# A change to a kernel

A Trainium2 kernel in raw Bass. Each change is traced through the code before it is run; then its result is given, and at the end why.

## The inputs

From the reference program:

~~~python
kernel_name = 'mk_xattn_ffn_d4_seqx_r8_f9d2dc'
~~~

The reference program's inputs, by name, type and shape:

~~~text
x: float32 [16, 128, 256]
ctx_2048: float32 [16, 128, 256]
fside_S2_0: float32 [128]
mask_SxS2_bc0: bool [128, 128]
mask_BxS2_bk0: bool [16, 128]
L0_xattn_Wq: float32 [256, 256]
L0_xattn_bq: float32 [256]
L0_xattn_Wk: float32 [64, 256]
L0_xattn_bk: float32 [64]
L0_xattn_Wv: float32 [64, 256]
L0_xattn_bv: float32 [64]
L0_xattn_Wo: float32 [256, 256]
L0_xattn_bo: float32 [256]
L0_ffn_w_gate: float32 [1024, 256]
L0_ffn_w_up: float32 [1024, 256]
L0_ffn_w_down: float32 [256, 1024]
L1_xattn_k: float32 [16, 256]
L1_ffn_w_norm: float32 [256]
L1_ffn_w_router: float32 [256, 32]
L1_ffn_w_gate: float32 [32, 256, 176]
L1_ffn_w_up: float32 [32, 256, 176]
L1_ffn_w_down: float32 [32, 176, 256]
L1_ffn_sw_gate: float32 [256, 704]
L1_ffn_sw_up: float32 [256, 704]
L1_ffn_sw_down: float32 [704, 256]
L1_ffn_w_shared_gate: float32 [256, 1]
L2_xattn_Wq: float32 [256, 256]
L2_xattn_Wk: float32 [64, 256]
L2_xattn_Wv: float32 [64, 256]
L2_xattn_Wfc: float32 [256, 256]
L2_xattn_bfc: float32 [256]
L2_ffn_Wr: float32 [16, 256]
L2_ffn_bias: float32 [16]
L2_ffn_Wg: float32 [16, 256, 128]
L2_ffn_Wu: float32 [16, 256, 128]
L2_ffn_Wd: float32 [16, 128, 256]
L2_ffn_sWg: float32 [256, 128]
L2_ffn_sWu: float32 [256, 128]
L2_ffn_sWd: float32 [128, 256]
L3_ffn_gate_kernel: float32 [256, 8]
L3_ffn_wi_0: float32 [8, 256, 256]
L3_ffn_wi_1: float32 [8, 256, 256]
L3_ffn_wo: float32 [8, 256, 256]
~~~

## The kernel

This version passes the check below. Parts that the changes do not touch are left out, as marked.

~~~python
from contextlib import ExitStack, contextmanager
import numpy as np
import concourse.bass as bass
from concourse import mybir
P = 128
B = 16
T = B * P
D = 256
KC = D // P
H, HD = 32, 8
G = 8
R = H // G
# ... lines 13 to 53 left out
def after(t, n):
    return not isinstance(t, int) or t >= n
def ahead(t, n, total=B):
    return not isinstance(t, int) or t + n < total
EPS_Q = float(np.float32(1e-5))
FF = 1024
# ... lines 60 to 64 left out
class Core:
    def __init__(self, nc, ctx, dram):
# ... lines 67 to 85 left out
        self.identb = self.sb("identb", [P, P], BF16)
        self.head_of_row = self.sb("head_of_row", [P, R])
# ... lines 88 to 91 left out
        self.ctxT = self.sb("ctxT_all", [P, KC, B, P], F32, self.early)
# ... lines 93 to 129 left out
def load_inputs(core):
    nc, dram = core.nc, core.dram
    with core.stage() as st:
        const = core.sem("load_const", st)
        x_in = [core.sem(f"x_in{n}", st) for n in range(B // X_PART)]
        band = core.sb("load_band", [P, 4, R], F32, st)
# ... lines 136 to 143 left out
        def _(pool):
            pool.memset(core.minus_half[:, :], -0.5).then_inc(const, 1)
            pool.memset(core.ident[:, :], 0.0).then_inc(const, 1)
            pool.memset(core.identb[:, :], 0.0).then_inc(const, 1)
            pool.wait_ge(const, 3)
            for m in (core.ident, core.identb):
# ... lines 150 to 153 left out
            pool.affine_select(out=band[:, :, :].rearrange("p g r -> p (g r)"), in_=band[:, :, :].rearrange("p g r -> p (g r)"), compare_op=ALU.is_ge, fill=0.0, base=0,
                               pattern=[[-HD, P // HD]], channel_multiplier=1).then_inc(const, 1)
            pool.wait_ge(const, 7)
            pool.affine_select(out=band[:, :, :].rearrange("p g r -> p (g r)"), in_=band[:, :, :].rearrange("p g r -> p (g r)"), compare_op=ALU.is_ge, fill=0.0, base=HD - 1,
                               pattern=[[HD, P // HD]], channel_multiplier=-1).then_inc(const, 1)
        @block.vector
        def _(dve):
# ... lines 161 to 164 left out
            dve.tensor_copy(core.same_block[:, :].rearrange("p (h i) -> p h i", i=HD),
                            band[:, :, :].rearrange("p g r -> p (g r)").unsqueeze(2).broadcast_to([P, P // HD, HD]))
            dve.drain()
            for rows, width in ((core.head_of_row, HD), (core.odd_head_of_row, 16)):
# ... lines 169 to 174 left out
def load_ahead(core, sp):
    for n, key in enumerate(("l0f_wg", "l0f_wu", "l0f_wd")):
        sp.dma_start(core.ffn_raw[n][:, :], core.dram[key]).then_inc(core.ffn_in[n], 16)
    sp.dma_start(core.had[:, :], core.dram["had"]).then_inc(core.had_in, 16)
    for c in range(KC):
        sp.dma_start(core.ctxT[:, c, :, :], core.dram["ctxT"][:, :, c, :].rearrange("b p t -> p b t"))\
# ... lines 181 to 183 left out
def hold_experts(core, name, ctx):
    E, FE = EXPERTS[name]
    FCH = min(FE, P)
    core.experts[name] = (core.sb(f"{name}_w_gu_all", [P, E * KC * 2 * FE], F32, ctx),
                          core.sb(f"{name}_w_d_all", [FCH, E * (FE // FCH) * D], F32, ctx))
def load_experts(core, sp, name):
    w_gu_all, w_d_all = core.experts[name]
    E = EXPERTS[name][0]
# ... lines 192 to 194 left out
def gqa_attention(core, name, w, masked):
    nc, dram = core.nc, core.dram
    with core.stage() as st:
# ... lines 198 to 201 left out
        wq, wk, wo = (sb(n, [P, KC, D]) for n in ("wq", "wk", "wo"))
        wv = sb("wv", [P, KC, G * HD])
        bias_o = sb("bias_o", [P, D])
        if masked:
            bias_q, bias_k = sb("bias_q", [P, KC]), sb("bias_k", [P, KC])
            bias_v = sb("bias_v", [P, G * HD])
            pad_u8, pair_u8 = sb("pad_u8", [P, T], U8), sb("pair_u8", [P, P], U8)
            pad_neg, pair_neg = sb("pad_neg", [P, T], BF16), sb("pair_neg", [P, P], BF16)
            mask = [sb(f"mask{u}", [P, P], BF16) for u in range(2)]
        ctxT = [sb(f"ctxT{u}", [P, KC, P]) for u in range(2)]
        xn = sb("xn", [P, D])
        xnT = sb("xnT", [P, KC, P])
        qT, kT = [sb(f"qT{u}", [P, KC, P]) for u in range(2)], sb("kT", [P, KC, P])
        k_head = [sb(f"k_head{u}", [P, KC, R, P]) for u in range(2)]
        v_aug = [sb(f"v_aug{u}", [P, G, 32]) for u in range(2)]
        neg_max = sb("neg_max", [P, 4, R])
        prob = [sb(f"prob{s}", [P, W4]) for s in range(8)]
        probT = [sb(f"probT{s}", [P, W4]) for s in range(8)]
        o_sb = [sb(f"o_sb{c}", [P, W4]) for c in range(2)]
        recip = sb("recip", [P, R, 4])
        attn = [sb(f"attn{u}", [P, D]) for u in range(2)]
        attnT = sb("attnT", [P, KC, P])
        y_sb = sb("y_sb", [P, D])
        ps_s = [core.ps(f"{name}_ps_s{s}", [P, W4], F32, st) for s in range(4)]
# ... lines 226 to 236 stand in the diff
        rstd_done = sem("rstd_done")
        block = st.enter_context(nc.Block())
        @block.sync
        def _(sp):
            def load_ctx(b, u):
                sp.dma_start(ctxT[u][:, :, :], dram["ctxT"][bass.ds(b, 1)].rearrange("a p c t -> p (a c) t"))\
                  .then_inc(ctx_in[u], 16)
            load_ctx(0, 0)
            for buf, key in ((wq, "wq"), (wk, "wk"), (wv, "wv"), (wo, "wo")):
                sp.dma_start(buf[:, :, :], dram[w[key]]).then_inc(w_in, 16)
            sp.dma_start(bias_o[:, :], dram[w["bo"]].partition_broadcast(P)).then_inc(w_in, 16)
            if masked:
                sp.dma_start(bias_q[:, :], dram[w["bq"]]).then_inc(w_in, 16)
                sp.dma_start(bias_k[:, :], dram[w["bk"]]).then_inc(w_in, 16)
                sp.dma_start(bias_v[:, :], dram[w["bv"]].partition_broadcast(P)).then_inc(w_in, 16)
                sp.dma_start(pair_u8[:, :], dram["pair_mask"]).then_inc(w_in, 16)
                sp.dma_start(pad_u8[:, :], dram["pad_mask"].partition_broadcast(P)).then_inc(w_in, 16)
            load_ctx(1, 1)
            if masked:
                load_ahead(core, sp)
            with sp.Fori(0, (B - 2) // 2) as i:
                for u in range(2):
                    sp.wait_ge(v_put, i * 2 + u + 1)
                    load_ctx(i * 2 + u + 2, u)
            if not masked:
                load_experts(core, sp, "l2f")
        @block.gpsimd
        def _(pool):
            all_rstd(pool, core, rstd_done)
            for u in range(2):
                pool.memset(v_aug[u][:, :, :], 0.0).then_inc(const_done, 1)
            pool.wait_ge(const_done, 2)
            for u in range(2):
                pool.memset(v_aug[u][:, :, HD], 1.0).then_inc(const_done, 1)
            if masked:
                pool.wait_ge(w_in, 16 * n_loads)
                pool.tensor_scalar(pair_neg[:, :], pair_u8[:, :], NEG, 1.0, ALU.mult, ALU.mult)
                pool.tensor_scalar(pad_neg[:, :], pad_u8[:, :], NEG, 1.0, ALU.mult, ALU.mult)
                pool.drain()
            def spread(b, u):
                if after(b, 2):
                    pool.wait_ge(s_put, b * G - G)
# ... lines 279 to 285 stand in the diff
                                       core.head_of_row[:, :].unsqueeze(2).broadcast_to([P, R, P]), ALU.mult)\
                        .then_inc(k_spread, 1)
            over_tiles(pool, spread)
        @block.vector
        def _(dve):
            def xn_of(b):
                if after(b, 1):
                    dve.wait_ge(xnT_put, b)
# ... lines 294 to 300 stand in the diff
                    dve.tensor_tensor(v_aug[u][:, :, 0:HD], psv, bias_v[:, :].rearrange("p (g d) -> p g d", g=G),
                                      ALU.add).then_inc(v_done, 1)
                else:
                    dve.tensor_copy(v_aug[u][:, :, 0:HD], psv).then_inc(v_done, 1)
            def find_max(b, c, j):
                n = b * G + 4 * c + j
                dve.wait_ge(s_put, n + 1)
                dve.tensor_reduce(neg_max[:, j, :], ps_s[j][:, :].rearrange("p (r k) -> p r k", r=R),
                                  AX.X, ALU.max, negate=True).then_inc(max_done, 1)
            def copy_probT(b, c, j):
                n = b * G + 4 * c + j
                dve.wait_ge(t_put, n + 1)
                if after(b, 1) and j == 0:
                    dve.wait_ge(pv_put, b * 2 + c - 1)
                dve.tensor_copy(probT[4 * c + j][:, :], ps_t[j % 2][:, :]).then_inc(t_done, 1)
            def weigh(b, u, c):
                dve.wait_ge(r_put, b * 2 + c + 1)
                o = ps_o[:, :].rearrange("p (r g e) -> p r g e", r=R, g=4)
                dve.reciprocal(recip[:, :, :], o[:, :, :, HD])
                dve.drain()
                if c == 0 and after(b, 2):
                    dve.wait_ge(a_put, b - 1)
                dve.tensor_tensor(attn[u][:, c * P:c * P + P].rearrange("p (g r d) -> p r g d", g=4, r=R),
                                  o[:, :, :, 0:HD], recip[:, :, :].unsqueeze(3).broadcast_to([P, R, 4, HD]),
                                  ALU.mult).then_inc(attn_done, 1)
            def add_to_x(b):
                dve.wait_ge(y_put, b + 1)
                dve.tensor_tensor(y_sb[:, :], ps_io[:, D:2 * D], bias_o[:, :], ALU.add).then_inc(y_read, 1)
                dve.drain()
# ... lines 330 to 365 stand in the diff
        def _(act):
# ... lines 367 to 389 stand in the diff
                if after(b, 1):
                    act.wait_ge(t_put, n - 7)
                for r in range(R):
                    last = act.activation(prob[4 * c + j][:, r * P:r * P + P], ps_s[j][:, r * P:r * P + P], ACT.Exp,
                                          bias=neg_max[:, j, r:r + 1])
                last.then_inc(exp_done, 1)
            def copy_o(b, c):
                act.wait_ge(pv_put, b * 2 + c + 1)
# ... lines 398 to 431 stand in the diff
                pe.wait_ge(xn_done, b + 1)
# ... lines 433 to 466 stand in the diff
                        pe.wait_ge(exp_done, b * G + 4 * c + j - 3)
                    pe.matmul(ps_s[j][:, :], qT[u][rows, c, :], k_head[u][rows, c, :, :].rearrange("p r k -> p (r k)"),
                              start=not masked, stop=True).then_inc(s_put, 1)
            def turn_prob(b, c, j):
                n = b * G + 4 * c + j
                pe.wait_ge(exp_done, n + 1)
                if c or j >= 2 or after(b, 1):
                    pe.wait_ge(t_done, n - 1)
                for r in range(R):
                    last = pe.transpose(ps_t[j % 2][:, r * P:r * P + P], prob[4 * c + j][:, r * P:r * P + P],
                                        core.ident[:, :])
                last.then_inc(t_put, 1)
            def weigh_values(b, c, u):
                pe.wait_ge(t_done, b * G + 4 * c + 4)
                if c == 0:
                    pe.wait_ge(v_done, b + 1)
                if c or after(b, 1):
                    pe.wait_ge(attn_done, b * 2 + c)
                for j in range(4):
                    last = pe.matmul(ps_o[32 * j:32 * j + 32, :], v_aug[u][:, 4 * c + j, :], probT[4 * c + j][:, :],
                                     start=True, stop=True)
                last.then_inc(pv_put, 1)
            def turn_o(b, c):
                pe.wait_ge(o_done, b * 2 + c + 1)
                for r in range(R):
                    last = pe.transpose(ps_o[:, r * P:r * P + P], o_sb[c][:, r * P:r * P + P], core.ident[:, :])
                last.then_inc(r_put, 1)
            def turn_attn(b, u):
# ... lines 495 to 502 stand in the diff
            def project_out(b):
                pe.wait_ge(a_done, b + 1)
                for c in range(KC):
# ... lines 506 to 545 stand in the diff
            project_out(B - 1)
def channel_attention(core, name):
    nc, dram = core.nc, core.dram
    CH, CD = 8, 16
    with core.stage() as st:
        def sb(n, shape, dt=F32):
            return core.sb(f"{name}_{n}", shape, dt, st)
        def sem(n):
            return core.sem(f"{name}_{n}", st)
        ctxT = [sb(f"ctxT{u}", [P, KC, P]) for u in range(2)]
        ctx = [sb(f"ctx{u}", [P, D]) for u in range(2)]
        xn = [sb(f"xn{u}", [P, D]) for u in range(2)]
        q_head = [sb(f"q_head{u}", [P, 2, D]) for u in range(2)]
        v_aug = [sb(f"v_aug{u}", [P, KC, CH, 32]) for u in range(2)]
        neg_max = sb("neg_max", [P, 4, 2])
# ... lines 561 to 565 left out
        ps_s = [core.ps(f"{name}_ps_s{s}", [P, W4], F32, st) for s in range(4)]
# ... lines 567 to 569 left out
        (const_done, xn_done, q_spread, v_done, s_put, max_done, exp_done, t_put, t_done_v, t_done_a, pv_put, o_done,
         r_put, attn_done, a_put, x_done) = (sem(n) for n in (
             "const_done", "xn_done", "q_spread", "v_done", "s_put", "max_done", "exp_done", "t_put",
             "t_done_v", "t_done_a", "pv_put", "o_done", "r_put", "attn_done", "a_put", "x_done"))
        ctx_in = [sem(f"ctx_in{u}") for u in range(2)]
        rstd_done = sem("rstd_done")
        block = st.enter_context(nc.Block())
        def ctx_loaded(eng, b, u):
            eng.wait_ge(ctx_in[u], (b - u) * 16 + 32)
        @block.sync
        def _(sp):
            def load_ctx(b, u):
                sp.dma_start(ctxT[u][:, :, :], dram["ctxT"][bass.ds(b, 1)].rearrange("a p c t -> p (a c) t"))\
                  .then_inc(ctx_in[u], 16)
                sp.dma_start(ctx[u][:, :], dram["ctx"][bass.ds(b, 1)].rearrange("a p d -> p (a d)"))\
                  .then_inc(ctx_in[u], 16)
            load_ctx(0, 0)
            load_ctx(1, 1)
            with sp.Fori(0, (B - 2) // 2) as i:
                for u in range(2):
                    sp.wait_ge(s_put, i * (2 * CH) + (u + 1) * CH)
                    sp.wait_ge(v_done, i * 2 + u + 1)
# ... lines 592 to 594 left out
        def _(pool):
            all_rstd(pool, core, rstd_done)
            for u in range(2):
                pool.memset(v_aug[u][:, :, :, :], 0.0).then_inc(const_done, 1)
            pool.wait_ge(const_done, 2)
            for u in range(2):
                pool.memset(v_aug[u][:, :, :, CD], 1.0).then_inc(const_done, 1)
            def spread(b, u):
                pool.wait_ge(xn_done, b + 1)
                if after(b, 2):
                    pool.wait_ge(s_put, b * CH - CH)
                pool.tensor_tensor(q_head[u][:, :, :], xn[u][:, :].unsqueeze(1).broadcast_to([P, 2, D]),
                                   core.odd_head_of_row[:, :].unsqueeze(2).broadcast_to([P, 2, D]), ALU.mult)\
# ... lines 608 to 610 left out
        def _(dve):
            def xn_of(b, u):
                if after(b, 2):
                    dve.wait_ge(q_spread, b - 1)
                normalise(dve, core, xn[u][:, :], b).then_inc(xn_done, 1)
            def find_max(b, c, j):
                dve.wait_ge(s_put, b * CH + 4 * c + j + 1)
                dve.tensor_reduce(neg_max[:, j, :], ps_s[j][:, :].rearrange("p (r k) -> p r k", r=2),
                                  AX.X, ALU.max, negate=True).then_inc(max_done, 1)
            def copy_probT(b, c, j):
                dve.wait_ge(t_put, b * CH + 4 * c + j + 1)
                if after(b, 1):
                    dve.wait_ge(pv_put, b * 2 + c - 1)
                dve.tensor_copy(probT[4 * c + j][:, :], ps_t[j % 2][:, :]).then_inc(t_done_v, 1)
            def weigh(b, u, c):
                dve.wait_ge(r_put, b * 2 + c + 1)
                o = ps_o[:, :].rearrange("p (m h e) -> p m h e", m=2, h=4)
                dve.reciprocal(recip[:, :, :], o[:, :, :, CD])
                dve.drain()
                if c == 0 and after(b, 2):
                    dve.wait_ge(a_put, b - 1)
                out = attn[u][:, :, :].rearrange("p m (h two d) -> p m h two d", two=2, d=CD)
                dve.tensor_tensor(out[:, :, :, c, :], o[:, :, :, 0:CD],
                                  recip[:, :, :].unsqueeze(3).broadcast_to([P, 2, 4, CD]), ALU.mult).then_inc(attn_done, 1)
            def add_to_x(b):
                dve.wait_ge(a_put, b + 1)
                dve.tensor_tensor(core.xt(b), core.xt(b), ps_out[:, :], ALU.add).then_inc(x_done, 1)
                dve.drain()
                row_stats(dve, core, b)
            def batch(b, u):
                for c in range(2):
                    if c == 0 and ahead(b, 1):
                        xn_of(b + 1, 1 - u)
                    find_max(b, c, 0)
                    find_max(b, c, 1)
                    before = (b, 0) if c else (b - 1, 1)
                    if c or after(b, 1):
                        copy_probT(*before, 1)
                    find_max(b, c, 2)
                    find_max(b, c, 3)
                    if c == 0 and after(b, 2):
                        add_to_x(b - 2)
                    if c or after(b, 1):
                        copy_probT(*before, 3)
                    if after(b, 1):
                        weigh(b - 1, 1 - u, c)
            dve.wait_ge(rstd_done, 1)
            xn_of(0, 0)
            over_tiles(dve, batch)
            copy_probT(B - 1, 1, 1)
            copy_probT(B - 1, 1, 3)
            weigh(B - 1, 1, 0)
            add_to_x(B - 2)
            weigh(B - 1, 1, 1)
            add_to_x(B - 1)
            finish_stats(dve, core)
        @block.scalar
        def _(act):
            def values(b, u):
                ctx_loaded(act, b, u)
                if after(b, 2):
                    act.wait_ge(pv_put, b * 2 - 2)
                act.activation(v_aug[u][:, :, :, 0:CD], ctxT[u][:, :, :].rearrange("p c (h d) -> p c h d", h=CH),
                               ACT.Copy).then_inc(v_done, 1)
            def exps(b, c, j):
                n = b * CH + 4 * c + j
                act.wait_ge(max_done, n + 1)
                if after(b, 1):
                    act.wait_ge(t_put, n - 7)
                for m in range(2):
                    last = act.activation(prob[4 * c + j][:, m * D:m * D + D], ps_s[j][:, m * D:m * D + D], ACT.Exp,
                                          bias=neg_max[:, j, m:m + 1])
                last.then_inc(exp_done, 1)
            def copy_probT(b, c, j):
                act.wait_ge(t_put, b * CH + 4 * c + j + 1)
                if after(b, 1):
                    act.wait_ge(pv_put, b * 2 + c - 1)
                act.activation(probT[4 * c + j][:, :], ps_t[j % 2][:, :], ACT.Copy).then_inc(t_done_a, 1)
            def copy_o(b, c):
                act.wait_ge(pv_put, b * 2 + c + 1)
                if after(b, 1):
                    act.wait_ge(r_put, b * 2 + c - 1)
                act.activation(o_sb[c][:, :], ps_o[:, :], ACT.Copy).then_inc(o_done, 1)
            def batch(b, u):
                for c in range(2):
                    before = (b, 0) if c else (b - 1, 1)
                    exps(b, c, 0)
                    if c or after(b, 1):
                        copy_probT(*before, 0)
                    exps(b, c, 1)
                    exps(b, c, 2)
                    if c or after(b, 1):
                        copy_probT(*before, 2)
                    exps(b, c, 3)
                    if after(b, 1):
                        copy_o(b - 1, c)
                    if c == 1 and ahead(b, 1):
                        values(b + 1, 1 - u)
            act.wait_ge(const_done, 4)
# ... lines 710 to 716 left out
        def _(pe):
            def scores(b, c, u):
                if c == 0:
                    ctx_loaded(pe, b, u)
                    pe.wait_ge(q_spread, b + 1)
                for m in range(2):
                    for j in range(4):
                        rows = slice(32 * j, 32 * j + 32)
                        if m == 0 and (c or after(b, 1)):
                            pe.wait_ge(exp_done, b * CH + 4 * c + j - 3)
                        mm = pe.matmul(ps_s[j][:, m * D:m * D + D], q_head[u][rows, c, m * P:m * P + P], ctx[u][rows, :],
                                       start=True, stop=True)
                        if m:
                            mm.then_inc(s_put, 1)
            def turn_prob(b, c, j):
                n = b * CH + 4 * c + j
                pe.wait_ge(exp_done, n + 1)
                if c or j >= 2 or after(b, 1):
                    pe.wait_ge((t_done_a, t_done_v)[j % 2], b * 4 + 2 * c + j // 2)
                for m in range(2):
                    for k in range(2):
                        last = pe.transpose(ps_t[j % 2][:, k * D + m * P:k * D + m * P + P],
                                            prob[4 * c + j][:, m * D + k * P:m * D + k * P + P], core.ident[:, :])
                last.then_inc(t_put, 1)
            def weigh_values(b, c, u):
                pe.wait_ge(t_done_a, b * 4 + 2 * c + 2)
                pe.wait_ge(t_done_v, b * 4 + 2 * c + 2)
                if c == 0:
                    pe.wait_ge(v_done, b + 1)
                if c or after(b, 1):
                    pe.wait_ge(attn_done, b * 2 + c)
                for k in range(2):
                    for j in range(4):
                        last = pe.matmul(ps_o[32 * j:32 * j + 32, :], v_aug[u][:, k, 2 * j + c, :],
                                         probT[4 * c + j][:, k * D:k * D + D], start=(k == 0), stop=(k == 1))
                last.then_inc(pv_put, 1)
            def turn_o(b, c):
                pe.wait_ge(o_done, b * 2 + c + 1)
                for m in range(2):
                    last = pe.transpose(ps_o[:, m * P:m * P + P], o_sb[c][:, m * P:m * P + P], core.ident[:, :])
                last.then_inc(r_put, 1)
            def turn_attn(b, u):
                pe.wait_ge(attn_done, b * 2 + 2)
                if after(b, 1):
                    pe.wait_ge(x_done, b)
                for m in range(2):
                    last = pe.transpose(ps_out[:, m * P:m * P + P], attn[u][:, m, :], core.ident[:, :])
                last.then_inc(a_put, 1)
            def batch(b, u):
                for c in range(2):
# ... lines 767 to 769 left out
                    before = (b, 0) if c else (b - 1, 1)
# ... lines 771 to 790 left out
def hadamard_ffn(core, name):
    nc, dram = core.nc, core.dram
    with core.stage() as st:
# ... lines 794 to 798 left out
        wq = [sb(f"w_int{n}", [P, KC * FF], BF16) for n in range(3)]
# ... lines 800 to 828 left out
        (const_done, sum_done, mean_put, scale_done, w_rounded, w_done, xq_done, deq_done, xqT_put, xqT_done, gate_put,
         up_put, silu_done, prod_done, mixed_done, mixT_put, mixT_done, had_put, b_scale, round_done, hq_done,
         hqT_put, hqT_done, y_put, x_done) = (sem(n) for n in (
# ... lines 832 to 837 left out
        def _(pool):
            all_rstd(pool, core, rstd_done)
            pool.memset(ones[:, :], 1.0).then_inc(const_done, 1)
            pool.memset(magic[:, :], MAGIC).then_inc(const_done, 1)
# ... lines 842 to 854 left out
        def _(dve):
# ... lines 856 to 864 left out
            def clip_weights():
                for n in range(3):
# ... lines 867 to 869 left out
                    dve.tensor_scalar(wq[n][:, :], raw[n][:, :], MAGIC, None, ALU.subtract).then_inc(w_done, 1)
# ... lines 871 to 909 left out
            def add_to_x(t, u):
                dve.wait_ge(y_put, t + 1)
                dve.scalar_tensor_tensor(out=core.xt(t), in0=ps_y, scalar=b_deq[u][:, :], in1=core.xt(t),
                                         op0=ALU.mult, op1=ALU.add).then_inc(x_done, 1)
                dve.drain()
                row_stats(dve, core, t)
# ... lines 916 to 936 left out
        def _(act):
            def copy_xqT(t, u):
# ... lines 939 to 941 left out
                act.activation(xqT[u][:, :, :].rearrange("p c t -> p (c t)"), ps_xqT, ACT.Copy).then_inc(xqT_done, 1)
# ... lines 943 to 948 left out
            def copy_mixedT(t, half):
# ... lines 950 to 952 left out
                act.activation(mixedT[:, half * W4:half * W4 + W4], ps_t[:, :], ACT.Copy).then_inc(mixT_done, 1)
# ... lines 954 to 959 left out
            def copy_hqT(t, half):
                act.wait_ge(hqT_put, 2 * t + half + 1)
                if after(t, 1) and half == 0:
                    act.wait_ge(y_put, t)
                act.activation(hqT[:, half * W4:half * W4 + W4], ps_hqT, ACT.Copy).then_inc(hqT_done, 1)
# ... lines 965 to 975 left out
            act.wait_ge(const_done, 2)
# ... lines 977 to 989 left out
        def _(pe):
# ... lines 991 to 1041 left out
            def down(t):
# ... lines 1043 to 1047 left out
                last.then_inc(y_put, 1)
# ... lines 1049 to 1061 left out
            pe.wait_ge(const_done, 2)
# ... lines 1063 to 1077 left out
def gated_long_conv(core, name):
# ... lines 1079 to 1081 left out
    with core.stage() as st:
# ... lines 1083 to 1086 left out
        ctxT, taps = core.ctxT, core.taps
# ... lines 1088 to 1093 left out
        ctx_in = [sem(f"ctx_in{r}") for r in range(RING)]
        rstd_done = sem("rstd_done")
        with ExitStack() as ph:
# ... lines 1097 to 1103 left out
            def _(sp):
                def load(b, r):
                    if after(b, RING):
                        sp.wait_ge(skipped, b - (RING - 1))
                    sp.dma_start(ctx[r][:, :], dram["ctx"][bass.ds(b, 1)].rearrange("a p d -> p (a d)"))\
                      .then_inc(ctx_in[r], 16)
# ... lines 1110 to 1114 left out
            def _(dve):
                dve.wait_ge(rstd_done, 1)
                dve.wait_ge(core.conv_in, 64)
                def gate(b, r):
                    u = r % 2
                    if after(b, 2):
                        dve.wait_ge(xnT_put, b - 1)
                    normalise(dve, core, xn[u][:, :], b).then_inc(xn_done, 1)
                    dve.drain()
                    dve.wait_ge(ctx_in[r], (b - r) * (16 // RING) + 16)
# ... lines 1125 to 1140 left out
            def _(act):
                def tile(b, u):
                    act.wait_ge(xnT_put, b + 1)
                    act.activation(vT[:, :, bass.ds(b, 1), :].rearrange("p c a t -> p c (a t)"),
                                   ps[u][:, 0:D].rearrange("p (c t) -> p c t", c=KC), ACT.Copy).then_inc(xnT_done, 1)
                over_tiles(act, tile)
            @block.tensor
            def _(pe):
                def tile(b, u):
                    pe.wait_ge(xn_done, b + 1)
# ... lines 1151 to 1241 left out
def moe_ffn(core, name, E, K, FE, capacity=None, shared=0, rms=False, biased=False, renorm=False, top_softmax=False,
# ... lines 1243 to 1250 left out
    with core.stage() as st:
# ... lines 1252 to 1266 left out
        before, onesb = sb("before", [P, P], BF16), sb("onesb", [P, P], BF16)
# ... lines 1268 to 1296 left out
        if biased:
            bias = sb("bias", [P, E])
# ... lines 1299 to 1888 left out
STAGES = {
# ... lines 1890 to 1895 left out
    "L0A": lambda core: gqa_attention(core, "l0a", dict(
        wq="l0a_wq", wk="l0a_wk", wv="l0a_wv", wo="l0a_wo", bq="l0a_bq", bk="l0a_bk", bv="l0a_bv", bo="l0a_bo"), True),
    "L2A": lambda core: gqa_attention(core, "l2a", dict(
        wq="l2a_wq", wk="l2a_wk", wv="l2a_wv", wo="l2a_wo", bo="l2a_bo"), False),
# ... lines 1900 to 1903 left out
        core = Core(nc, ctx, dram)
        core.out = out
# ... lines 1906 to 1980 left out
~~~

## The check

Each version is built for the chip and then run in the instruction-level simulator with its race detector on. The run must end, and the outputs must be finite and agree with the reference within bounds. A version can fail by a data race, a semaphore race, a deadlock, NaN or inf, wrong values, a read of memory that it has not written, or a refusal by the build. The simulator fills memory that was never written with NaN and refuses most reads of bytes that still belong to an earlier tile.

## Change 1, to the kernel above

~~~diff
--- before.py
+++ after.py
@@ -226,11 +226,11 @@
         ps_t = [core.ps(f"{name}_ps_t{s}", [P, W4], F32, st) for s in range(2)]
         ps_o = core.ps(f"{name}_ps_o", [P, W4], F32, st)
         ps_io = core.ps(f"{name}_ps_io", [P, W4], F32, st)
-        (w_in, const_done, mask_done, xn_done, xnT_put, xnT_done, qk_put, qk_done,
+        (w_in, const_done, mask_done, xn_done, xnT_put, xnT_done, q_put, q_done, k_put, k_done,
          k_spread, v_put, v_done, s_put, max_done, exp_done, t_put, t_done, pv_put, o_done, r_put, attn_done,
          a_put, a_done, y_put, y_read) = (sem(n) for n in (
-             "w_in", "const_done", "mask_done", "xn_done", "xnT_put", "xnT_done", "qk_put",
-             "qk_done", "k_spread", "v_put", "v_done", "s_put", "max_done", "exp_done", "t_put", "t_done",
+             "w_in", "const_done", "mask_done", "xn_done", "xnT_put", "xnT_done", "q_put", "q_done",
+             "k_put", "k_done", "k_spread", "v_put", "v_done", "s_put", "max_done", "exp_done", "t_put", "t_done",
              "pv_put", "o_done", "r_put", "attn_done", "a_put", "a_done", "y_put", "y_read"))
         ctx_in = [sem(f"ctx_in{u}") for u in range(2)]
         n_loads = 10 if masked else 5
@@ -279,7 +279,7 @@
                 if masked:
                     pool.tensor_tensor(mask[u][:, :], pair_neg[:, :], pad_neg[:, bass.ds(b * P, P)], ALU.add)\
                         .then_inc(mask_done, 1)
-                pool.wait_ge(qk_done, b * 4 + 4)
+                pool.wait_ge(k_done, b * 2 + 2)
                 for c in range(KC):
                     pool.tensor_tensor(k_head[u][:, c, :, :],
                                        kT[:, c:c + 1, :].broadcast_to([P, R, P]),
@@ -294,7 +294,7 @@
                 normalise(dve, core, xn[:, :], b).then_inc(xn_done, 1)
             def values(b, u):
                 dve.wait_ge(v_put, b + 1)
-                psv = ps_io[:, 0:G * HD].rearrange("p (g d) -> p g d", g=G)
+                psv = ps_io[:, D:D + G * HD].rearrange("p (g d) -> p g d", g=G)
                 if after(b, 2):
                     dve.wait_ge(pv_put, b * 2 - 2)
                 if masked:
@@ -330,36 +330,50 @@
                 dve.tensor_tensor(core.xt(b), core.xt(b), y_sb[:, :], ALU.add)
                 dve.drain()
                 row_stats(dve, core, b)
+            def copy_attnT(b):
+                dve.wait_ge(a_put, b + 1)
+                if after(b, 1):
+                    dve.wait_ge(y_put, b)
+                dve.tensor_copy(attnT[:, :, :].rearrange("p c t -> p (c t)"), ps_io[:, 0:D]).then_inc(a_done, 1)
             def batch(b, u):
-                for c in range(2):
-                    if c == 0 and ahead(b, 1):
-                        xn_of(b + 1)
-                    for j in range(4):
-                        find_max(b, c, j)
-                    before = (b, 0) if c else (b - 1, 1)
-                    if c or after(b, 1):
-                        copy_probT(*before, 0)
-                        copy_probT(*before, 1)
-                    if c == 0 and after(b, 2):
-                        add_to_x(b - 2)
-                    if c or after(b, 1):
-                        copy_probT(*before, 2)
-                        copy_probT(*before, 3)
-                    if c == 1 and ahead(b, 1):
-                        values(b + 1, 1 - u)
-                    if after(b, 1):
-                        weigh(b - 1, 1 - u, c)
+                if after(b, 2):
+                    weigh(b - 2, u, 1)
+                if ahead(b, 1):
+                    xn_of(b + 1)
+                for j in range(4):
+                    find_max(b, 0, j)
+                if after(b, 1):
+                    copy_probT(b - 1, 1, 0)
+                    copy_probT(b - 1, 1, 1)
+                if ahead(b, 1):
+                    values(b + 1, 1 - u)
+                if after(b, 2):
+                    copy_attnT(b - 2)
+                if after(b, 1):
+                    copy_probT(b - 1, 1, 2)
+                    copy_probT(b - 1, 1, 3)
+                if after(b, 2):
+                    add_to_x(b - 2)
+                if after(b, 1):
+                    weigh(b - 1, 1 - u, 0)
+                for j in range(4):
+                    find_max(b, 1, j)
+                for j in range(4):
+                    copy_probT(b, 0, j)
             dve.wait_ge(rstd_done, 1)
             xn_of(0)
             dve.wait_ge(w_in, 16 * n_loads)
             dve.wait_ge(const_done, 4)
             values(0, 0)
             over_tiles(dve, batch)
+            weigh(B - 2, 0, 1)
             for j in range(4):
                 copy_probT(B - 1, 1, j)
+            copy_attnT(B - 2)
+            add_to_x(B - 2)
             weigh(B - 1, 1, 0)
-            add_to_x(B - 2)
             weigh(B - 1, 1, 1)
+            copy_attnT(B - 1)
             add_to_x(B - 1)
             finish_stats(dve, core)
         @block.scalar
@@ -367,23 +381,29 @@
             def copy_xnT(b):
                 act.wait_ge(xnT_put, b + 1)
                 if after(b, 1):
-                    act.wait_ge(qk_put, b)
+                    act.wait_ge(q_put, b)
                 act.activation(xnT[:, :, :].rearrange("p c t -> p (c t)"), ps_io[:, 0:D], ACT.Copy)\
                     .then_inc(xnT_done, 1)
-            def copy_qk(b, u):
-                act.wait_ge(qk_put, b + 1)
+            def copy_k(b):
+                act.wait_ge(k_put, b + 1)
                 if after(b, 1):
                     act.wait_ge(k_spread, b * 2)
+                for c in range(KC):
+                    if masked:
+                        act.activation(kT[:, c, :], ps_io[:, c * P:c * P + P], ACT.Identity, bias=bias_k[:, c:c + 1])\
+                            .then_inc(k_done, 1)
+                    else:
+                        act.activation(kT[:, c, :], ps_io[:, c * P:c * P + P], ACT.Copy).then_inc(k_done, 1)
+            def copy_q(b, u):
+                act.wait_ge(q_put, b + 1)
                 if after(b, 2):
                     act.wait_ge(s_put, b * G - G)
-                for n, (to, bias) in enumerate(((kT, "k"), (qT[u], "q"))):
-                    for c in range(KC):
-                        src = ps_io[:, (KC - KC * n + c) * P:(KC - KC * n + c + 1) * P]
-                        if masked:
-                            act.activation(to[:, c, :], src, ACT.Identity,
-                                           bias=(bias_q if bias == "q" else bias_k)[:, c:c + 1]).then_inc(qk_done, 1)
-                        else:
-                            act.activation(to[:, c, :], src, ACT.Copy).then_inc(qk_done, 1)
+                for c in range(KC):
+                    src = ps_io[:, D + c * P:D + c * P + P]
+                    if masked:
+                        act.activation(qT[u][:, c, :], src, ACT.Identity, bias=bias_q[:, c:c + 1]).then_inc(q_done, 1)
+                    else:
+                        act.activation(qT[u][:, c, :], src, ACT.Copy).then_inc(q_done, 1)
             def exps(b, c, j):
                 n = b * G + 4 * c + j
                 act.wait_ge(max_done, n + 1)
@@ -398,34 +418,32 @@
                 if after(b, 1):
                     act.wait_ge(r_put, b * 2 + c - 1)
                 act.activation(o_sb[c][:, :], ps_o[:, :], ACT.Copy).then_inc(o_done, 1)
-            def copy_attnT(b):
-                act.wait_ge(a_put, b + 1)
+            def batch(b, u):
+                exps(b, 0, 0)
+                exps(b, 0, 1)
+                if ahead(b, 1):
+                    copy_k(b + 1)
+                exps(b, 0, 2)
+                exps(b, 0, 3)
                 if after(b, 1):
-                    act.wait_ge(y_put, b)
-                act.activation(attnT[:, :, :].rearrange("p c t -> p (c t)"), ps_io[:, 0:D], ACT.Copy)\
-                    .then_inc(a_done, 1)
-            def batch(b, u):
-                for c in range(2):
-                    exps(b, c, 0)
-                    exps(b, c, 1)
-                    if c == 1 and ahead(b, 1):
-                        copy_qk(b + 1, 1 - u)
-                    if c == 0 and after(b, 2):
-                        copy_attnT(b - 2)
-                    exps(b, c, 2)
-                    exps(b, c, 3)
-                    if after(b, 1):
-                        copy_o(b - 1, c)
-                    if c == 0 and ahead(b, 1):
-                        copy_xnT(b + 1)
+                    copy_o(b - 1, 0)
+                exps(b, 1, 0)
+                exps(b, 1, 1)
+                if ahead(b, 1):
+                    copy_xnT(b + 1)
+                exps(b, 1, 2)
+                exps(b, 1, 3)
+                if ahead(b, 1):
+                    copy_q(b + 1, 1 - u)
+                if after(b, 1):
+                    copy_o(b - 1, 1)
             copy_xnT(0)
             act.wait_ge(w_in, 16 * n_loads)
-            copy_qk(0, 0)
+            copy_q(0, 0)
+            copy_k(0)
             over_tiles(act, batch)
             copy_o(B - 1, 0)
-            copy_attnT(B - 2)
             copy_o(B - 1, 1)
-            copy_attnT(B - 1)
         @block.tensor
         def _(pe):
             def turn_xn(b):
@@ -433,34 +451,43 @@
                 if after(b, 3):
                     pe.wait_ge(y_read, b - 2)
                 elif b:
-                    pe.wait_ge(v_done, b)
+                    pe.wait_ge(v_done, b + 1)
                 for c in range(KC):
                     last = pe.transpose(ps_io[:, c * P:c * P + P], xn[:, c * P:c * P + P], core.ident[:, :])
                 last.then_inc(xnT_put, 1)
-            def project_qk(b, u):
+            def project_q(b):
                 pe.wait_ge(xnT_done, b + 1)
+                for m in range(KC):
+                    for c in range(KC):
+                        last = pe.matmul(ps_io[:, D + m * P:D + m * P + P], wq[:, c, m * P:m * P + P], xnT[:, c, :],
+                                         start=(c == 0), stop=(c == KC - 1))
+                last.then_inc(q_put, 1)
+            def project_k(b, u):
                 pe.wait_ge(ctx_in[u], (b - u) * 8 + 16)
-                for n, (wt, src) in enumerate(((wq, xnT), (wk, ctxT[u]))):
-                    for m in range(KC):
-                        for c in range(KC):
-                            last = pe.matmul(ps_io[:, (n * KC + m) * P:(n * KC + m + 1) * P],
-                                             wt[:, c, m * P:m * P + P], src[:, c, :], start=(c == 0), stop=(c == KC - 1))
-                last.then_inc(qk_put, 1)
+                pe.wait_ge(q_done, b * 2 if after(b, 1) else 2)
+                for m in range(KC):
+                    for c in range(KC):
+                        last = pe.matmul(ps_io[:, m * P:m * P + P], wk[:, c, m * P:m * P + P], ctxT[u][:, c, :],
+                                         start=(c == 0), stop=(c == KC - 1))
+                last.then_inc(k_put, 1)
             def project_v(b, u):
-                pe.wait_ge(qk_done, b * 4 + 4)
+                pe.wait_ge(k_done, b * 2 + 2)
                 for c in range(KC):
-                    last = pe.matmul(ps_io[:, 0:G * HD], ctxT[u][:, c, :], wv[:, c, :], start=(c == 0), stop=(c == KC - 1))
+                    last = pe.matmul(ps_io[:, D:D + G * HD], ctxT[u][:, c, :], wv[:, c, :], start=(c == 0), stop=(c == KC - 1))
                 last.then_inc(v_put, 1)
+            def masks(b, c, u):
+                if not masked:
+                    return
+                if c == 0:
+                    pe.wait_ge(mask_done, b + 1)
+                for j in range(4):
+                    if c or after(b, 1):
+                        pe.wait_ge(exp_done, b * G + 4 * c + j - 3)
+                    pe.matmul(ps_s[j][:, :].rearrange("p (r k) -> p r k", r=R), core.identb[:, :],
+                              mask[u][:, :].unsqueeze(1).broadcast_to([P, R, P]), start=True, stop=False)
             def scores(b, c, u):
-                if masked:
-                    if c == 0:
-                        pe.wait_ge(mask_done, b + 1)
-                    for j in range(4):
-                        if c or after(b, 1):
-                            pe.wait_ge(exp_done, b * G + 4 * c + j - 3)
-                        pe.matmul(ps_s[j][:, :].rearrange("p (r k) -> p r k", r=R), core.identb[:, :],
-                                  mask[u][:, :].unsqueeze(1).broadcast_to([P, R, P]), start=True, stop=False)
                 pe.wait_ge(k_spread, b * 2 + c + 1)
+                pe.wait_ge(q_done, b * 2 + c + 1)
                 for j in range(4):
                     rows = slice(32 * j, 32 * j + 32)
                     if not masked and (c or after(b, 1)):
@@ -495,8 +522,6 @@
                 pe.wait_ge(attn_done, b * 2 + 2)
                 if not ahead(b, 2):
                     pe.wait_ge(y_read, b)
-                else:
-                    pe.wait_ge(v_done, b + 3)
                 for c in range(KC):
                     last = pe.transpose(ps_io[:, c * P:c * P + P], attn[u][:, c * P:c * P + P], core.ident[:, :])
                 last.then_inc(a_put, 1)
@@ -506,40 +531,52 @@
                     last = pe.matmul(ps_io[:, D:2 * D], attnT[:, c, :], wo[:, c, :], start=(c == 0), stop=(c == KC - 1))
                 last.then_inc(y_put, 1)
             def batch(b, u):
-                for c in range(2):
-                    scores(b, c, u)
-                    if c == 0 and after(b, 2):
-                        turn_attn(b - 2, u)
-                    if c == 1 and ahead(b, 1):
-                        project_qk(b + 1, 1 - u)
-                    before = (b, 0) if c else (b - 1, 1)
-                    if c or after(b, 1):
-                        turn_prob(*before, 0)
-                        turn_prob(*before, 1)
-                    if after(b, 1):
-                        weigh_values(b - 1, c, 1 - u)
-                    if c == 0 and after(b, 2):
-                        project_out(b - 2)
-                    if c == 1 and ahead(b, 1):
-                        project_v(b + 1, 1 - u)
-                    if c or after(b, 1):
-                        turn_prob(*before, 2)
-                        turn_prob(*before, 3)
-                    if c == 0 and ahead(b, 1):
-                        turn_xn(b + 1)
-                    if after(b, 1):
-                        turn_o(b - 1, c)
+                masks(b, 0, u)
+                if after(b, 2):
+                    turn_o(b - 2, 1)
+                scores(b, 0, u)
+                if ahead(b, 1):
+                    project_k(b + 1, 1 - u)
+                if after(b, 1):
+                    turn_prob(b - 1, 1, 0)
+                    turn_prob(b - 1, 1, 1)
+                    weigh_values(b - 1, 0, 1 - u)
+                if ahead(b, 1):
+                    project_v(b + 1, 1 - u)
+                if after(b, 2):
+                    turn_attn(b - 2, u)
+                if after(b, 1):
+                    turn_prob(b - 1, 1, 2)
+                    turn_prob(b - 1, 1, 3)
+                if after(b, 2):
+                    project_out(b - 2)
+                masks(b, 1, u)
+                if after(b, 1):
+                    turn_o(b - 1, 0)
+                scores(b, 1, u)
+                if ahead(b, 1):
+                    turn_xn(b + 1)
+                turn_prob(b, 0, 0)
+                turn_prob(b, 0, 1)
+                if after(b, 1):
+                    weigh_values(b - 1, 1, 1 - u)
+                if ahead(b, 1):
+                    project_q(b + 1)
+                turn_prob(b, 0, 2)
+                turn_prob(b, 0, 3)
             turn_xn(0)
             pe.wait_ge(w_in, 16 * n_loads)
-            project_qk(0, 0)
+            project_q(0)
+            project_k(0, 0)
             project_v(0, 0)
             over_tiles(pe, batch)
+            turn_o(B - 2, 1)
             for j in range(4):
                 turn_prob(B - 1, 1, j)
             weigh_values(B - 1, 0, 1)
-            turn_o(B - 1, 0)
             turn_attn(B - 2, 0)
             project_out(B - 2)
+            turn_o(B - 1, 0)
             weigh_values(B - 1, 1, 1)
             turn_o(B - 1, 1)
             turn_attn(B - 1, 1)
~~~

### Trace

1. The hunks in order:
   - Semaphores: `qk_put`/`qk_done` split into `q_put`, `q_done`, `k_put`, `k_done`.
   - Pool `spread`: waits `k_done >= 2b+2`.
   - DVE `values`: reads `ps_io[:, D:D+64]` instead of `0:64`.
   - DVE batch: reordered; `copy_attnT` moves here from ACT; `weigh(b-2, u, 1)` now opens the batch and `values(b+1)` sits between two pairs of `copy_probT(b-1, 1, *)`.
   - ACT: `copy_k` (columns 0:D), `copy_q` (D:2D), new order.
   - PE `turn_xn`: `v_done` b becomes b+1. `project_q`, `project_k`, `project_v` use new columns; `masks` is split from `scores`.
   - PE `turn_attn`: loses `pe.wait_ge(v_done, b + 3)`.
   - PE batch and tail: reordered.

2. Semaphore split. `copy_k` and `copy_q` each increment once per c, so both counts stand at 2b+2 after tile b. `spread(b)` waits `k_done` 2b+2, which matches. `scores(b,c)` waits `q_done` 2b+c+1, reached by `copy_q(b)`. `k_spread` still counts two per tile. The counts agree.

3. Start-up. PE: `turn_xn(0)`, `project_q(0)` after `xnT_done >= 1`, then `project_k(0)` with `q_done >= 2`. ACT: `copy_xnT(0)`, `copy_q(0)`, `copy_k(0)`. `project_v(0)` waits `k_done >= 2`, and DVE `values(0,0)` waits `v_put >= 1`. Every wait has its producer earlier, so tile 0's projections complete.

4. Trip b=0. PE: `masks(0,0)`, `scores(0,0)`, `project_k(1)` (`q_done >= 2`, met), `project_v(1)` (`k_done >= 4`), `masks(0,1)`, `scores(0,1)`, `turn_xn(1)` (`v_done >= 2`), `turn_prob(0,0,0..1)`, `project_q(1)`, `turn_prob(0,0,2..3)`. DVE: `xn_of(1)`, four `find_max`, `values(1,1)` without a `pv_put` wait since `after(1,2)` is false, four `find_max`, four `copy_probT(0,0,*)`. ACT interleaves `copy_k(1)`, `copy_xnT(1)`, `copy_q(1)` with the exps. All waits can be met. Afterwards `t_done` = 4 and `pv_put` = 0.

5. Trip b=1 on DVE. In order: `xn_of(2)`, `find_max(1,0,0..3)`, `copy_probT(0,1,0)`, `copy_probT(0,1,1)`, then `values(2, 0)`. The first copy has `after(0,1)` false, so it waits on no `pv_put`. After the two copies `t_done` reaches 6.

6. Can `values(2,0)` proceed? Its lines are `dve.wait_ge(v_put, b + 1)` and, under `if after(b, 2)`, `dve.wait_ge(pv_put, b * 2 - 2)`. With b=2 they ask `v_put >= 3` and `pv_put >= 2`. `after` is true both for the integer 2 and for a symbolic index, so the form of the left-out `over_tiles` does not alter this. `v_put` 3 comes from `project_v(2)`. `pv_put` counts one per `weigh_values`: (0,0) gives 1 and (0,1) gives 2. DVE therefore needs `weigh_values(0,1,0)` completed.

7. Where is `weigh_values(0,1,0)`? In PE trip b=1 it is `weigh_values(b - 1, 1, 1 - u)`, after `turn_prob(1,0,1)`. Its first line is `pe.wait_ge(t_done, b * G + 4 * c + 4)`, which is 0+4+4 = 8. The only increment of `t_done` is in DVE `copy_probT`. Numbers 7 and 8 are `copy_probT(0,1,2)` and `copy_probT(0,1,3)`, which the DVE batch issues after `values(b + 1, 1 - u)`. The Trainium skill states that the VectorE queue is strict FIFO, so those copies cannot pass the waiting `values`.

8. Is there another way to `pv_put` 2? `.then_inc(pv_put, 1)` stands once, at the end of `weigh_values`, and PE calls it for (0,0) and then (0,1). Before that, `weigh_values(0,0)` waits `t_done >= 4`, met, and raises `pv_put` to 1. So DVE holds at `pv_put >= 2` with the value 1, and PE cannot reach 2 without `t_done >= 8`, held at 6.

9. Did the earlier code have this cycle? There `values(b + 1, 1 - u)` stood in the c=1 half. By then all four `copy_probT(b-1,1,*)` had been issued in the c=0 half, and PE had `weigh_values(b-1,1)` before `project_v(b+1)`. The reorder put `values` two copies too early, while its `pv_put` constant, which protects `v_aug[0]` from tile 0's last reader, stayed unchanged.

10. How far do the other engines get? PE passes `project_v(2)` and stalls no later than the `t_done >= 8` wait. It may stop sooner: `turn_o(0,0)` can run after `copy_o(0,0)`, but `scores(1,1)` gives maxima that the stalled DVE never finds. ACT stalls on `max_done` for `exps(1,1,0)`. Nothing on those queues feeds `t_done`.

11. `turn_attn` without the `v_done` wait. At b=2 PE would issue `project_v(3)` (`ps_io` D:D+64), then `turn_attn(0)` (`ps_io` 0:D) after only `attn_done >= 2`, raised by `weigh(0,·,1)` at the head of DVE trip 2. `values(3)` reads the same 2 KiB bank on DVE later in that trip. No line orders that read with the transpose's write, and the Trainium skill says that disjoint columns of one bank and quadrant still collide. This is a second fault, but it belongs to trip 2, which comes after the hold in trip 1.

12. `project_out(b-2)` overwrites the V columns, but waits `a_done` from `copy_attnT`, issued on DVE after `values`, whose `a_done` increment follows it. For n = 1 and 2, `turn_xn(n)` waits `v_done >= n+1`; from n = 3 on `y_read` covers it. `weigh_values` waits `attn_done` before rewriting `ps_o`. `attn` reuse waits `a_put`. These close.

13. Operands: `copy_attnT` as a DVE copy from PSUM to SBUF is legal, the matmul outputs lie inside one bank, and no buffer is added. No refusal is visible.

14. Ranking. The cycle between DVE `values(2,0)` (needs `pv_put` 2) and PE `weigh_values(0,1)` (needs `t_done` 8 from later DVE copies) depends on no timing and is met in the second tile. The bank conflict of step 11 lies behind it. The forecast is a hang.

Verdict before the run: it deadlocks (chance of passing: 2 in 100).

### Result

The version failed with a data race.

~~~text
PsumBankConflict: PSUM bank conflict (core 0): PE WRITE(l0a_ps_io) and the earlier DVE READ(l0a_ps_io) both use PSUM bank 7, partitions 0-31, and nothing orders them: the earlier instruction is DVE instruction #40 and engine PE is only synchronized with DVE instructions through #39.
Prior Instruction I-280 : DVE TensorTensor wait:S[l0a_v_put]>=1 out=[dt.float32@l0a_v_aug0_set:[[256, 128], [32, 8], [1, 8]]] in=[dt.float32@l0a_ps_io_set+256:[[512, 128], [1, 64]], dt.float32@l0a_bias_v_set:[[64, 128], [1, 64]]] op=AluOpType.add  update:S[l0a_v_done]++1
Current Instruction I-1295 :  PE Matmult wait:S[l0a_q_done]>=2 out=[dt.float32@l0a_ps_io_set:[[512, 128], [1, 128]]] in=[dt.float32@l0a_ctxT1_set:[[256, 128], [1, 128]], dt.float32@l0a_wk_set:[[512, 128], [1, 128]]] start_tensor_calc=True stop_tensor_calc=False tile_size=(128, 128) tile_position=(0, 0) 
~~~

## Trying a fix

The earlier party is DVE #40, `values(0, 0)`: it reads `ps_io` from column 256, waits `v_put` 1 and raises `v_done`. The later is PE in `project_k(1)`: its operand is `ctxT1`, its wait `q_done` 2. They share PSUM bank 7. `q_done` comes from ACT, and PE knows DVE only through #39. Change 1 let a K projection follow a V projection without a `v_done` wait. A repair needs `v_done >= b` there. Steps 6 to 8's cycle still lies behind, and restoring step 11's wait before `turn_attn` would close another cycle while `values` needs `weigh_values(b-1, 1)`. So `project_v` and `values` move to the trip's end, behind `q_done`; `turn_attn` and the first `turn_xn` calls then need `k_done`, which `project_v` had supplied.

~~~diff
--- before.py
+++ after.py
@@ -346,6 +346,4 @@
                     copy_probT(b - 1, 1, 0)
                     copy_probT(b - 1, 1, 1)
-                if ahead(b, 1):
-                    values(b + 1, 1 - u)
                 if after(b, 2):
                     copy_attnT(b - 2)
@@ -361,4 +359,6 @@
                 for j in range(4):
                     copy_probT(b, 0, j)
+                if ahead(b, 1):
+                    values(b + 1, 1 - u)
             dve.wait_ge(rstd_done, 1)
             xn_of(0)
@@ -452,5 +452,5 @@
                     pe.wait_ge(y_read, b - 2)
                 elif b:
-                    pe.wait_ge(v_done, b + 1)
+                    pe.wait_ge(k_done, b * 2 + 2)
                 for c in range(KC):
                     last = pe.transpose(ps_io[:, c * P:c * P + P], xn[:, c * P:c * P + P], core.ident[:, :])
@@ -466,4 +466,6 @@
                 pe.wait_ge(ctx_in[u], (b - u) * 8 + 16)
                 pe.wait_ge(q_done, b * 2 if after(b, 1) else 2)
+                if after(b, 1):
+                    pe.wait_ge(v_done, b)
                 for m in range(KC):
                     for c in range(KC):
@@ -473,4 +475,5 @@
             def project_v(b, u):
                 pe.wait_ge(k_done, b * 2 + 2)
+                pe.wait_ge(q_done, b * 2 + 2)
                 for c in range(KC):
                     last = pe.matmul(ps_io[:, D:D + G * HD], ctxT[u][:, c, :], wv[:, c, :], start=(c == 0), stop=(c == KC - 1))
@@ -523,4 +526,6 @@
                 if not ahead(b, 2):
                     pe.wait_ge(y_read, b)
+                if ahead(b, 3):
+                    pe.wait_ge(k_done, b * 2 + 8)
                 for c in range(KC):
                     last = pe.transpose(ps_io[:, c * P:c * P + P], attn[u][:, c * P:c * P + P], core.ident[:, :])
@@ -542,6 +547,4 @@
                     turn_prob(b - 1, 1, 1)
                     weigh_values(b - 1, 0, 1 - u)
-                if ahead(b, 1):
-                    project_v(b + 1, 1 - u)
                 if after(b, 2):
                     turn_attn(b - 2, u)
@@ -565,4 +568,6 @@
                 turn_prob(b, 0, 2)
                 turn_prob(b, 0, 3)
+                if ahead(b, 1):
+                    project_v(b + 1, 1 - u)
             turn_xn(0)
             pe.wait_ge(w_in, 16 * n_loads)
~~~

Each write of `ps_io` now waits for the bank's previous reader: K behind `v_done`, attention behind `k_done`, V behind `q_done`. In trip 1 `values(2, 0)` follows the copies that bring `t_done` to 8, and PE issues `weigh_values(0, 1)` before `project_v(2)`, so `pv_put` reaches 2. No buffer or semaphore is added. The risk lies in the left-out `over_tiles`, which likely peels the first and last tiles; the last trip skips the new `k_done` wait through `ahead(b, 3)`. Chance of passing: 88 in 100.

The patched version passed the check.

The run confirms that the patched version passes, in the simulator only, not on a chip. The patch cures the fault by real order. It gives up the early place of `project_v` and `values`, so that part of the change is lost. The `v_done` wait in `project_k` answers the reported message; the move and the `k_done` and `q_done` waits were not tested alone. Staging V in SBUF might keep its projection early (not tried). The remark on `over_tiles` guesses at left-out lines. The remark that restoring the wait before `turn_attn` would close another cycle is wrong: at `turn_attn(b - 2)` the removed line asks `v_done >= b + 1`, which is `values(b)`, issued one trip earlier, and the patched `project_k(b + 1)` waits for that same count just before. Only a wait there for `values(b + 1)` would close a cycle.

## Why change 1 failed

In the passing kernel `turn_xn(1)` waited `pe.wait_ge(v_done, b)` and preceded `project_qk(1)` on PE, so DVE's read of V was ordered before the K projection's write. After the change `turn_xn(1)` follows `project_k(1)`, too late to protect it.

The Trainium skill's PSUM page says that a TensorE write and a VectorE access in one bank and quadrant at the same time collide even at disjoint columns, raising an error and mostly giving the reader wrong data. On a chip the read could be harmed if the two overlapped in time (not run).

The trace in hindsight. The waits of step 4 can be met, as it says, but it missed the race. It passed "`project_k(1)` (`q_done >= 2`, met)" as a liveness check and never asked who else was still reading the bank. The printed code showed that PE had met no `v_done` wait by then.

Step 11 knew the bank rule but applied it only to `turn_attn(0)` against `values(3)` in trip 2, and there it is false. `values(3)` waits `pv_put >= 4` before it reads, and the fourth increment comes from `weigh_values(1, 1)`, which PE issues after `turn_attn(0)`. So that read was ordered after the transpose's write. Step 12 credited `turn_xn(1)` with its `v_done` wait without checking what precedes it. Step 14 ranked the cycle first, though the unordered access lies in trip 0, and it repeats the false conflict of step 11.

The cycle of steps 5 to 8 recounts correctly, but no run reached it, since the race came first. Step 9 is too narrow in calling `values` two copies too early, and steps 7 and 10 miss a nearer wait. In PE trip 1 `turn_xn(2)` asks `v_done` >= 3 and stands before `weigh_values(0,1)`, so `values(2,0)` placed just after those copies would still wait in a cycle.

The patched version removes both links: `values` follows the copies at the trip's end, and the early `turn_xn` calls wait on `k_done` instead.

To carry over. When a reorder moves a PE write ahead of the instruction whose wait guarded it, list every other engine's read or write of the same PSUM bank and quadrant, disjoint columns included, and find the wait or chain of waits that orders each with that write, in the first trip as in the later ones.
